# A change to a kernel

A Trainium2 kernel in raw Bass. Each change is traced through the code before it is run; then its result is given, and at the end why.

## The inputs

From the reference program:

~~~python
kernel_name = 'mk_vit_tower_cls_d2_tok_img1024_r4_108501'
~~~

The reference program's inputs, by name, type and shape:

~~~text
x: float32 [8, 1, 512, 256]
cls_tok: float32 [1, 1, 256]
L0_tok_w_qkv: float32 [768, 256]
L0_tok_b_qkv: float32 [768]
L0_tok_w_out: float32 [256, 256]
L0_tok_b_out: float32 [256]
L0_attn_W_alpha_w: float32 [256, 256]
L0_attn_W_alpha_b: float32 [256]
L0_attn_W_B_w: float32 [256, 256]
L0_attn_W_B_b: float32 [256]
L0_attn_W_C_w: float32 [256, 256]
L0_attn_W_C_b: float32 [256]
L0_attn_D_param: float32 [256]
L0_attn_ln_w: float32 [256]
L0_attn_ln_b: float32 [256]
L0_ffn_w1: float32 [1024, 256]
L0_ffn_conv_w: float32 [1024, 1, 3]
L0_ffn_conv_b: float32 [1024]
L0_ffn_w2: float32 [256, 1024]
L1_attn_W_in: float32 [1024, 256]
L1_attn_conv_w: float32 [512, 1, 4]
L1_attn_conv_b: float32 [512]
L1_attn_A_log: float32 [512, 16]
L1_attn_W_dt: float32 [512, 64]
L1_attn_b_dt: float32 [512]
L1_attn_W_B: float32 [16, 256]
L1_attn_W_C: float32 [16, 256]
L1_attn_W_out: float32 [256, 512]
L1_ffn_w_gate: float32 [1024, 256]
L1_ffn_w_up: float32 [1024, 256]
L1_ffn_w_down: float32 [256, 1024]
~~~

## The kernel

This version passes the check below. Parts that the changes do not touch are left out, as marked.

~~~python
from collections import namedtuple
from contextlib import ExitStack
import numpy as np
import concourse.bass as bass
from concourse import mybir
F32 = mybir.dt.float32
BF16 = mybir.dt.bfloat16
ALU = mybir.AluOpType
ACT = mybir.ActivationFunctionType
AX_X = mybir.AxisListType.X
B, S, D = 8, 512, 256
T = S + 1
P = 128
# ... lines 14 to 20 left out
DI, NS, DTR = 512, 16, 64
DT = DI // P
PAIR = 2
# ... lines 24 to 59 left out
GU_ORDER = ["G0", "G1"] + [n for c in range(HT - 2) for n in (f"G{c + 2}", f"U{c}")] + [f"U{HT - 2}", f"U{HT - 1}"]
# ... lines 61 to 69 left out
def plan_fills():
# ... lines 71 to 104 left out
    order.append(("first", 0))
# ... lines 106 to 162 left out
Ahead = namedtuple("Ahead", "full high rest mid low stacked")
def build(nc, x, w, scratch, out):
    with ExitStack() as ctx:
# ... lines 166 to 168 left out
        def signal(name):
            signals.append(ctx.enter_context(nc.semaphore(name)))
            return signals[-1]
# ... lines 172 to 186 left out
        first = sb("first", [P, PAIR, 32])
        b0 = sb("b0", [P, PAIR, NS, DT])
        wy0 = sb("wy0", [P, PAIR * KT])
        dx0 = sb("dx0", [P, PAIR, DT]); y0 = sb("y0", [P, DT, PAIR])
# ... lines 191 to 205 left out
        mid = sb("mid", [P, PAIR * 4 * DT * T])
# ... lines 207 to 210 left out
        mb = mid[:, 0:H * S].bitcast(BF16)
# ... lines 212 to 218 left out
        vaug = mid[:, H * S:H * S + PAIR * QT * H * 32].rearrange("p (b k h e) -> p b k h e", b=PAIR, k=QT, h=H)
        spare_v = [mid[:, H * S + n * S:H * S + n * S + S] for n in range(4)]
# ... lines 221 to 245 left out
        def mid2(p, n):
            o = p * 4 * DT * T + n * KT * T
            return mid[:, o:o + KT * T].rearrange("p (c t) -> p c t", c=KT)
        def mid1(p, n):
            o = p * 4 * DT * T + n * T
            return mid[:, o:o + T]
        def mid4(p, n):
            o = p * 4 * DT * T + n * DT * T
            return mid[:, o:o + DT * T].rearrange("p (c t) -> p c t", c=DT)
        def mid_bf(p, n, c):
            o = p * 4 * DT * T + n * KT * T
            return mid[:, o:o + c * T // 2 + c % 2].bitcast(BF16)[:, 0:c * T].rearrange("p (c t) -> p c t", c=c)
# ... lines 258 to 326 left out
        setup_pool = ctx.enter_context(nc.semaphore("setup_pool"))
        setup_dve = ctx.enter_context(nc.semaphore("setup_dve"))
        setup_act = ctx.enter_context(nc.semaphore("setup_act"))
        stored = ctx.enter_context(nc.semaphore("stored"))
        x_in = [ctx.enter_context(nc.semaphore(f"x_in{p}")) for p in range(PAIR)]
        at_first = Ahead(*[ctx.enter_context(nc.semaphore(f"at_first_{n}")) for n in Ahead._fields])
        n_ln, n_q = 5 * PAIR, 4 * PAIR
        full = [signal(f"slot{k}_full") for k in range(4)]
        qk_high = signal("qk_high")
        qk_rest = signal("qk_rest")
        ahead = Ahead(*[signal(f"ahead_{n}") for n in Ahead._fields])
        qk_mid = signal("qk_mid")
        qk_low = signal("qk_low")
        v_ready = signal("v_ready")
        pads = signal("pads")
        parts_stored = signal("parts_stored")
        stacked0 = [signal(f"stacked0{j}") for j in range(NG)]
        stacked1 = [signal(f"stacked1{j}") for j in range(NG)]
        unit_full = signal("unit_full")
        unit_free = signal("unit_free")
        nm_done = signal("nm_done")
        nm_stacked = signal("nm_stacked")
        st_full = signal("st_full")
        probs_ready = signal("probs_ready")
        pv_done = signal("pv_done")
        o_copied = signal("o_copied")
        l_shuffled = signal("l_shuffled")
        l_inverse = signal("l_inverse")
        o_steps = signal("o_steps")
        o_normed = signal("o_normed")
        l_steps = signal("l_steps")
        cls_ready = signal("cls_ready")
        ln_centered = signal("ln_centered")
        ln_squared = signal("ln_squared")
        ln_rstd = signal("ln_rstd")
        ln_normed = signal("ln_normed")
        affine = signal("affine")
        alpha_ready = signal("alpha_ready")
        u_ready = signal("u_ready")
        l0_scanned = signal("l0_scanned")
        h1_part = signal("h1_part")
        h1_ready = signal("h1_ready")
        absmax_part = signal("absmax_part")
        token_max = signal("token_max")
        rows_copied = signal("rows_copied")
        q_scale = signal("q_scale")
        q_scaled = signal("q_scaled")
        pool_scaled = signal("pool_scaled")
        q_first = signal("q_first")
        q_lifted = signal("q_lifted")
        q_ready = signal("q_ready")
        f_copied = signal("f_copied")
        f_pool = signal("f_pool")
        f_dve = signal("f_dve")
        f_mid = signal("f_mid")
        f_tap1 = signal("f_tap1")
        f_tap2 = signal("f_tap2")
        f_silu = signal("f_silu")
        res_scaled = signal("res_scaled")
        h_ready = signal("h_ready")
        m_tap0 = signal("m_tap0")
        m_tap = signal("m_tap")
        m_silu = signal("m_silu")
        z_silu = signal("z_silu")
        bc_split = signal("bc_split")
        sp_pre = signal("sp_pre")
        sp_act = signal("sp_act")
# ... lines 394 to 400 stand in the diff
        first_copied = signal("first_copied")
        first_state = signal("first_state")
        b_turned = signal("b_turned")
        dtx_full = signal("dtx_full")
        dtx_turned = signal("dtx_turned")
        diagonals = signal("diagonals")
        bx_full = signal("bx_full")
        decay = signal("decay")
        c_copied = signal("c_copied")
        b_used = signal("b_used")
        b_copied = signal("b_copied")
        b_pool = signal("b_pool")
        tail_pool = signal("tail_pool")
        tail_dve = signal("tail_dve")
        y_tail = signal("y_tail")
        scanned = signal("scanned")
        hc_ready = signal("hc_ready")
        y_summed = signal("y_summed")
        gated = signal("gated")
        w_full = signal("w_full")
        w_copied = signal("w_copied")
        w_first_full = signal("w_first_full")
        w_first = signal("w_first")
        h3_ready = signal("h3_ready")
        g_copied = signal("g_copied")
        g_pool = signal("g_pool")
        g_dve = signal("g_dve")
        g_silu = signal("g_silu")
        prod = signal("prod")
        prod_abs = signal("prod_abs")
        prod_max = signal("prod_max")
        half_max = signal("half_max")
        taps_ready = signal("taps_ready")
        raw_n = KT * HID
        raws = [big[:, o:o + raw_n] for o in (0, raw_n, 2 * W8, 2 * W8 + raw_n, 2 * W8 + 2 * raw_n)]
        CLAMPED = [8 + 5 + 2 + n for n in (3, 5, 7, 9, 10)]
        raw_w = [(w1, "w1"), (w2, "w2"), (wg, "wg"), (wu, "wu"), (wd, "wd")]
        qk_weights = [(wq, "wq"), (wk, "wk")]
        n_qk = len(qk_weights) + 1
        plain = [(wv, "wv"), (wo, "wo"), (wa, "wa"), (wB, "wB"), (wC, "wC"), (wx, "wx"),
                 (wz, "wz"), (wbc, "wbc"), (wout, "wout")]
        n_plain = len(plain) + 2
        wtot = psum[:, 2 * (1 - NEXT[0] % 2) * BANK:2 * (1 - NEXT[0] % 2) * BANK + 8]
        def heads_of(part, j):
            o = j % 2 * (P // 2)
            return scratch[part, j // 2, o:o + P // 2].rearrange("(d h) q -> d h q", d=HD)
        def col(name, k=0):
            return vec[:, VEC[name] + k:VEC[name] + k + 1]
        def q_of(q, p):
            return q * PAIR + p + 1
        def ln_of(q, p):
            return q_of(max(q - 1, 0), p)
        numbers = [sig.num for sig in signals]
        signal_range = range(min(numbers), max(numbers) + 1)
        def q_step(q, p, n):
            return PAIR * sum(Q_STEPS[:q]) + p * Q_STEPS[q] + n
        def q_inverse(q, p):
            return q_step(q, p, 4 if q == 3 else 2)
        readers = {}
        for p in range(PAIR):
            for q in (0, 2, 3, 4):
                readers[f"mean{q}", p] = (ln_centered, ln_of(q, p))
                readers[f"var{q}", p] = (ln_rstd, 2 * PAIR * max(q, 1) + (2 * p if q == 4 else p) + 1)
            for q in range(4):
                readers[f"T{q}", p] = (token_max, 2 * q_of(q, p))
                readers[f"I{q}", p] = (rows_copied, 2 * q_of(q, p) - 1)
                readers[f"S{q}", p] = (rows_copied, 2 * q_of(q, p))
# ... lines 468 to 475 left out
            for c in range(HT):
# ... lines 477 to 479 left out
                readers[f"G{c}", p] = (g_copied if c in POOL_G else g_dve, tile_count(POOL_G, p, c))
# ... lines 481 to 490 left out
        readers["first", 0] = (b_turned, 1)
# ... lines 492 to 502 left out
        def _(sp):
# ... lines 504 to 524 left out
            def stack_first(sems):
                for part, made in enumerate((sems.high, sems.mid, sems.low)):
# ... lines 527 to 532 left out
            def turn(i, last):
# ... lines 534 to 548 left out
                def stack_rest(j):
                    if j == NG // 2:
                        sp.wait_ge(at_first.mid, 4)
# ... lines 552 to 587 left out
        def _(pe):
# ... lines 589 to 600 left out
            def turn_products(i, last):
# ... lines 602 to 660 left out
                def token_rows(q, pairs=range(PAIR)):
                    for p in pairs:
                        if f"I{q}_{p}" in WARM:
                            warm(f"I{q}", p, WARM[f"I{q}_{p}"])
                        for name, which, step in (("I", 2, q_inverse(q, p)), ("S", 3, q_step(q, p, Q_STEPS[q]))):
# ... lines 666 to 668 left out
                            for c, (t0, n) in enumerate(CHUNKS):
                                mm = nc.tensor.matmul(o[:, t0:t0 + n], tok[0:n, p, which, c:c + 1].broadcast_to([n, P]),
# ... lines 671 to 809 left out
                        if s == CONV_LAG + PE_CONV[0]:
                            pe.wait_ge(taps_ready, 3 * len(PE_CONV) + 2 * PAIR)
                        pe.wait_ge(f_pool, tile_count(POOL_F, p, c))
                        convolve(p, c)
                for p in range(PAIR):
                    token_maxima(1, (p,))
                    token_rows(1, (p,))
                down_project(0, "g", w2)
                layer_norm(3, lambda p: hres[:, p])
                warm("d0", 0, WARM["LN3"])
                def step_products(p):
                    pe.wait_ge(ln_normed, q_of(3, p))
                    for c in range(DT):
                        fill(f"d{c}", p, [(wdt[:, c * P:(c + 1) * P], big_un(p)[:, 0])])
                def inputs(name, p):
                    wt, c = (wx if name[0] == "x" else wz), int(name[1])
                    fill(name, p, [(wt[:, k, c * P:(c + 1) * P], big_un(p)[:, k]) for k in range(KT)])
                step_products(0)
                for p in range(PAIR):
                    if p:
                        pe.wait_ge(ln_normed, q_of(3, p))
                    fill("bc", p, [(wbc[:, k], big_un(p)[:, k]) for k in range(KT)], rows=96)
                step_products(1)
                for c in range(DT):
                    inputs(f"x{c}", 0)
                slot_free("first", 0)
                pe.wait_ge(bc_first, 1)
                nc.tensor.matmul(flat_slot("first", 0)[:, 0:PAIR * 32], ones96[:, :],
                                 bc0[:, :, :].rearrange("p b r -> p (b r)"), start=True, stop=True)
                pe.wait_ge(bc_split, 6 * PAIR)
                for p in range(PAIR):
                    for q in range(QT):
                        o = PAIR * 32 + (QT * p + q) * NS
                        mm = nc.tensor.matmul(flat_slot("first", 0)[:, o:o + NS], bcp[:, p, 1 + q * P:1 + (q + 1) * P],
                                              sel[:, 0:NS], start=True, stop=True)
                mm.then_inc(full[FILLS["first", 0][0]], 1)
                for name, p in IN_ORDER:
                    inputs(name, p)
                pe.wait_ge(bc_split, 6 * PAIR)
                def spread_row(k, r, o):
                    return nc.tensor.matmul(o, sel[:, r:r + 1].broadcast_to([96, P]), bcp[:, k // NS, 1:T],
                                            start=True, stop=True)
                def spread_b(k):
                    if k:
                        pe.wait_ge(b_copied, k)
                    else:
                        pe.wait_ge(z_silu, LAST_Z)
                    spread_row(k, k % NS, b_psum).then_inc(b_spread, 1)
                def spread_c(k):
                    if k:
                        pe.wait_ge(c_copied, k)
                    else:
                        pe.wait_ge(w_first, 1)
                    if k and by_pe(k - 1):
                        pe.wait_ge(scanned, DT * k)
                    if k % NS == 2:
                        pe.wait_ge(dtx_turned, k // NS + 1)
                    spread_row(k, NS + k % NS, c_psum).then_inc(c_spread, 1)
                def add_y(k, c):
                    n = k % NS
                    if c == 0:
                        pe.wait_ge(hc_ready, k + 1)
                    if n == 0 and k:
                        pe.wait_ge(gated, c + 1)
                    mm = nc.tensor.matmul(y_psum[:, c], ident[:, :], st(1, k)[:, c], start=(n == 0), stop=(n == NS - 1))
                    if c == DT - 1:
# ... lines 876 to 882 stand in the diff
                    mm.then_inc(dtx_full, 1)
                def multiply_b(k):
                    pe.wait_ge(c_copied, k + 1)
                    pe.wait_ge(diagonals, QT * (PE_STEPS.index(k) + 1))
                    for q in range(QT):
                        mm = nc.tensor.matmul(c_parts[:, q], dtx_t(k // NS)[:, q], diagonal(k)[:, q], start=True, stop=True)
                    mm.then_inc(bx_full, 1)
                def project_first():
                    pe.wait_ge(z_silu, DT * PAIR)
                    pe.wait_ge(first_state, PAIR + 6)
                    for c in range(KT):
                        for k in range(DT):
                            mm = nc.tensor.matmul(c_psum[:, PAIR * c:PAIR * c + PAIR], wout[:, k, c * P:(c + 1) * P],
                                                  y0[:, k, :], start=(k == 0), stop=(k == DT - 1))
                    mm.then_inc(w_first_full, 1)
                def project(o, p, c):
                    for k in range(DT):
                        mm = nc.tensor.matmul(o, wout[:, k, c * P:(c + 1) * P], mid4(p, 0)[:, k, 1:T],
                                              start=(k == 0), stop=(k == DT - 1))
                    return mm
                spread_b(0)
                project_first()
                spread_b(1)
                spread_c(0)
                for k in range(PAIR * NS):
                    if k + 2 < PAIR * NS:
                        spread_b(k + 2)
                    if k % NS == 1:
                        turn_dtx(k // NS, k)
                    if k >= PAIR * NS - 2:
                        c = k - (PAIR * NS - 2)
                        if c:
                            pe.wait_ge(w_copied, 1)
                        else:
                            pe.wait_ge(b_copied, NS * PAIR)
                            pe.wait_ge(gated, DT)
                        project(b_psum, 0, c).then_inc(w_full, 1)
                    if k:
                        add_y(k - 1, 0)
                    if k + 1 < PAIR * NS:
                        spread_c(k + 1)
                    if k:
                        add_y(k - 1, 1)
                        add_y(k - 1, 2)
                    if by_pe(k + 1):
                        multiply_b(k + 1)
                    if k:
                        add_y(k - 1, 3)
                for n, c in enumerate(TAIL_ORDER):
                    if c < TAIL_DVE:
                        pe.wait_ge(tail_pool, c + 1)
                    else:
                        pe.wait_ge(tail_dve, c - TAIL_DVE + 1)
                    nc.tensor.matmul(y_psum[:, c], ident[:, :], st(1, PAIR * NS - 1)[:, c], start=False,
                                     stop=True).then_inc(y_tail, 1)
                def mean4(p):
                    pe.wait_ge(h3_ready, 3 * p + 3)
                    fill("mean4", p, [(mean_w[:, :], hres[:, p, k]) for k in range(KT)])
                def variance4(p):
                    pe.wait_ge(ln_squared, ln_of(4, p))
                    fill("var4", p, [(mean_w[:, :], mid2(p, 2)[:, k]) for k in range(KT)])
                def project_last(c):
                    slot_free(f"w{c}", 1)
                    project(flat_slot(f"w{c}", 1), 1, c).then_inc(full[FILLS[f"w{c}", 1][0]], 1)
                pe.wait_ge(scanned, DT * NS * PAIR)
                mean4(0)
# ... lines 949 to 958 left out
                for p in range(PAIR):
                    for n, name in enumerate(GU_ORDER):
# ... lines 961 to 967 left out
                        wt, c = (wg if name[0] == "G" else wu), int(name[1])
# ... lines 969 to 999 left out
        def _(act):
# ... lines 1001 to 1012 left out
            def mid_ahead(sems, k):
                act.wait_ge(sems.rest, k + 1)
                run(parts[0][:, 1, QK_PLACE[k]], rest0[k], ACT.Copy).then_inc(sems.mid, 1)
            def turn_functions(i, last):
# ... lines 1017 to 1130 left out
                def step_inputs(p):
                    for c in range(DT):
                        wait_full(act, f"d{c}", p)
                        run(mid4(p, 2)[:, c], slot(f"d{c}", p), ACT.Identity, bias=col("bdt", c)).then_inc(sp_pre, 1)
                def absolute(p):
                    act.wait_ge(sp_pre, DT * (p + 1))
                    run(mid4(p, 3), mid4(p, 2), ACT.Abs).then_inc(sp_act, 1)
                def exponential(p):
                    act.wait_ge(sp_act, 3 * p + 1)
                    run(mid4(p, 3), mid4(p, 3), ACT.Exp, scale=-1.0).then_inc(sp_act, 1)
                def logarithm(p):
                    act.wait_ge(sp_act, 3 * p + 2)
                    run(big4(p, 0), mid4(p, 3), ACT.Ln, bias=1.0).then_inc(sp_act, 1)
                def first_tap(p, c):
                    wait_full(act, f"x{c}", p)
                    run(mid4(p, 0)[:, c], slot(f"x{c}", p), ACT.Identity, bias=col("mb", c),
                                  scale=col("mw", 4 * c + 3)).then_inc(m_tap0, 1)
                def silu(p, c):
                    act.wait_ge(m_tap, 3 * (DT * p + c) + 3)
                    run(mid4(p, 0)[:, c], mid4(p, 0)[:, c], ACT.Silu).then_inc(m_silu, 1)
                def silu_z(p, c):
                    wait_full(act, f"z{c}", p)
                    run(mid4(p, 1)[:, c], slot(f"z{c}", p), ACT.Silu).then_inc(z_silu, 1)
# ... lines 1154 to 1164 left out
                wait_full(act, "first", 0)
                run(first[:, :, :].rearrange("p b r -> p (b r)"), flat_slot("first", 0)[:, 0:PAIR * 32],
                    ACT.Copy).then_inc(first_copied, 1)
                run(b_t.rearrange("p b q n -> p (b q n)"),
                    flat_slot("first", 0)[:, PAIR * 32:PAIR * 32 + PAIR * QT * NS], ACT.Copy).then_inc(b_turned, 1)
# ... lines 1170 to 1191 left out
                act.wait_ge(dt_ready, PAIR)
# ... lines 1193 to 1206 left out
                for p in range(PAIR):
                    for n in range(NS):
                        k = NS * p + n
                        for c in range(DT):
# ... lines 1211 to 1220 left out
                            run(decays(j), mid4(p, 2)[:, c, 1:T], ACT.Exp,
# ... lines 1222 to 1252 left out
                for s in range(PAIR * HT + 5):
# ... lines 1254 to 1258 left out
                    if s < PAIR * HT and c in POOL_G:
                        wait_full(act, f"G{c}", p)
                        run(big8(p, 0)[:, c], slot(f"G{c}", p), ACT.Copy).then_inc(g_copied, 1)
# ... lines 1262 to 1305 left out
        def _(dve):
# ... lines 1307 to 1309 left out
            def over_channels(row, tiles=KT):
                return row.unsqueeze(1).broadcast_to([P, tiles, T])
# ... lines 1312 to 1340 left out
            def low_ahead(sems, k):
                dve.wait_ge(sems.mid, k + 1)
# ... lines 1343 to 1366 left out
            def turn_vectors(i, last):
# ... lines 1368 to 1456 left out
                def add_v(p, c):
                    wait_full(dve, f"v{c}", p)
                    V.tensor_tensor(vaug[:, p, 2 * c:2 * c + 2, :, 0:HD],
                                    flat_slot(f"v{c}", p).rearrange("p (t h e) -> p t h e", t=2, h=H),
                                    bv[:, :].rearrange("p (h e) -> p h e", h=H).unsqueeze(1).broadcast_to(
# ... lines 1462 to 1583 left out
                    if s == HT + 5:
                        dve.wait_ge(f_silu, HT)
                        half_max_of(0, 1)
                    if s == 2 * HT + 2:
                        dve.wait_ge(f_silu, HT + 4)
                        half_max_of(1, 0)
                scales(1, 0)
                dve.wait_ge(f_silu, HT * PAIR)
                half_max_of(1, 1)
                scale_tiles(1, 0)
                scales(1, 1)
                round_tiles(1, 0)
                scale_tiles(1, 1)
                round_tiles(1, 1)
                add_ffn(0, "g")
                layer_norm(3, lambda p: hres[:, p])
                def split_bc(p):
                    ps, dst = slot("bc", p, 96), bcp[:, p, 0:T]
                    r1, r2 = big_sq(p)[0:96, 0], big_sq(p)[0:96, 1]
                    wait_full(dve, "bc", p)
                    V.tensor_copy(dst, ps).then_inc(bc_split, 1)
                    dve.wait_ge(bc_split, 6 * p + 1)
                    V.tensor_tensor(r1, ps, dst, ALU.subtract).then_inc(bc_split, 1)
                    dve.wait_ge(bc_split, 6 * p + 2)
                    V.tensor_copy(dst[32:64], r1[32:64]).then_inc(bc_split, 1)
                    V.tensor_copy(dst[64:96], r1[64:96]).then_inc(bc_split, 1)
                    dve.wait_ge(bc_split, 6 * p + 4)
                    V.tensor_tensor(r2[64:96], r1[64:96], dst[64:96], ALU.subtract).then_inc(bc_split, 1)
                    dve.wait_ge(bc_split, 6 * p + 5)
                    V.tensor_copy(dst[64:96], r2[64:96]).then_inc(bc_split, 1)
                def round_up(p):
                    dve.wait_ge(sp_act, 3 * p + 2)
                    affine2(big4(p, 1), mid4(p, 3), 1.0, 1.0, ALU.add, ALU.subtract).then_inc(sp_round, 1)
                def taps(p, c):
                    k = DT * p + c
                    dve.wait_ge(m_tap0, k + 1)
                    xp, acc = slot(f"x{c}", p), mid4(p, 0)[:, c]
                    for n in range(1, 4):
                        if n > 1:
                            dve.wait_ge(m_tap, 3 * k + n - 1)
                        V.scalar_tensor_tensor(out=acc[:, n:T], in0=xp[:, 0:T - n], scalar=col("mw", 4 * c + 3 - n),
                                               in1=acc[:, n:T], op0=ALU.mult, op1=ALU.add).then_inc(m_tap, 1)
                def step_sizes(p):
                    flat = mid4(p, 2).rearrange("p c t -> p (c t)")
                    dve.wait_ge(sp_sum, 2 * p + 2)
                    V.scalar_tensor_tensor(out=flat, in0=flat, scalar=0.0,
                                                       in1=big4(p, 1).rearrange("p c t -> p (c t)"),
                                                       op0=ALU.max, op1=ALU.add).then_inc(dt_ready, 1)
                split_bc(0)
                split_bc(1)
                dve.wait_ge(bc_split, 6 * PAIR)
                V.tensor_tensor(bc0[:, :, :], sel[:, :].unsqueeze(1).broadcast_to([96, PAIR, 32]),
                                bcp[:, :, 0:1].broadcast_to([96, PAIR, 32]), ALU.mult).then_inc(bc_first, 1)
                round_up(0)
                for c in range(DT):
                    taps(0, c)
                step_sizes(0)
                round_up(1)
                for c in range(DT):
                    taps(1, c)
                dve.wait_ge(first_copied, 1)
                for p in range(PAIR):
                    V.tensor_tensor(bxc0[:, p], first[:, p, 0:NS], first[:, p, NS:2 * NS], ALU.mult).then_inc(
                        first_state, 1)
                dve.wait_ge(first_state, PAIR)
                V.tensor_reduce(s0[:, :], bxc0[:, :, :], AX_X, ALU.add).then_inc(first_state, 1)
# ... lines 1650 to 1672 stand in the diff
                    dve.wait_ge(y_summed, NS)
                    V.tensor_tensor(mid4(0, 0)[:, c, 1:T], y_psum[:, c], mid4(0, 1)[:, c, 1:T],
                                    ALU.mult).then_inc(gated, 1)
                def add_first(p):
                    V.tensor_tensor(hres[:, p, :, 0], hres[:, p, :, 0],
                                    wy0[:, :].rearrange("p (c b) -> p b c", b=PAIR)[:, p], ALU.add).then_inc(
                        h3_ready, 1)
                def add_output(p, c, a):
                    V.tensor_tensor(hres[:, p, c, 1:T], hres[:, p, c, 1:T], a, ALU.add).then_inc(h3_ready, 1)
                def finish_scan():
                    k = PAIR * NS - 1
                    dve.wait_ge(c_copied, k + 1)
                    dve.wait_ge(y_summed, k - 1)
                    for c in range(TAIL_DVE, DT):
                        dve.wait_ge(scanned, DT * k + c + 1)
                        V.tensor_tensor(st(1, k)[:, c], st(0, k)[:, c], c_psum, ALU.mult).then_inc(tail_dve, 1)
                    dve.wait_ge(w_first, 1)
                    add_first(0)
                    dve.wait_ge(w_copied, 1)
                    add_output(0, 0, mid1(0, 10)[:, 1:T])
                    dve.wait_ge(w_full, 2)
                    add_output(0, 1, b_psum)
                    for n, c in enumerate(TAIL_ORDER):
                        dve.wait_ge(y_tail, n + 1)
# ... lines 1697 to 1702 stand in the diff
                                           in1=mid4(p, 1)[:, :, 0], op0=ALU.mult, op1=ALU.mult).then_inc(first_state, 1)
                dve.wait_ge(first_state, PAIR + 6)
                for k in range(PAIR * NS):
                    p, n = divmod(k, NS)
                    if k and k + 1 < PAIR * NS:
                        spread(k + 1)
                    dve.wait_ge(b_used, k + 1)
                    for c in range(DT):
                        dve.wait_ge(decay, DT * k + c + 1)
                        if c == b_dve(k):
                            dve.wait_ge(b_pool, k + 1)
                        bx = st(0, k)[:, c]
                        if c >= b_end(k):
                            dve.wait_ge(bx_full, PE_STEPS.index(k) + 1)
                            bx = c_psum
                        V.tensor_tensor_scan(st(0, k)[:, c], decays(DT * k + c), bx, b0[:, p, n, c:c + 1],
                                             ALU.mult, ALU.add).then_inc(scanned, 1)
                        if k == 0 and c == 1:
                            spread(1)
                        if k == NS + 1:
                            gate(c)
                finish_scan()
                def centre4(p):
                    wait_full(dve, "mean4", p)
                    V.tensor_tensor(mid2(p, 0), hres[:, p], over_channels(slot("mean4", p)), ALU.subtract).then_inc(
                        ln_centered, 1)
                def normalise4(p):
                    dve.wait_ge(ln_rstd, 8 * PAIR + 2 * p + 2)
                    V.tensor_tensor(mid2(p, 0), mid2(p, 0), over_channels(mid1(p, 14)), ALU.mult).then_inc(ln_normed, 1)
                    dve.wait_ge(ln_normed, q_of(4, p))
                    absmax(2, p, mid2(p, 0))
                centre4(0)
                add_first(1)
                wait_full(dve, "w0", 1)
                add_output(1, 0, flat_slot("w0", 1))
                normalise4(0)
                wait_full(dve, "w1", 1)
                add_output(1, 1, flat_slot("w1", 1))
                scales(2, 0)
                centre4(1)
                quantise(2, 0, mid2(0, 0), mid2(0, 2), mid_bf(0, 1, 2))
                normalise4(1)
                for s in range(PAIR * HT + 6):
                    if s == AT_T2:
                        scales(2, 1)
                    if s == AT_I2 + 1:
                        quantise(2, 1, mid2(1, 0), mid2(1, 2), mid_bf(1, 1, 2))
                    if s == AT_T3:
                        scales(3, 0)
                    p, c = divmod(s, HT)
                    if s < PAIR * HT and c not in POOL_G:
                        dve.wait_ge(rows_copied, 2 * q_of(2, p))
                        wait_full(dve, f"G{c}", p)
                        V.tensor_tensor(big8(p, 0)[:, c], slot(f"G{c}", p), mid1(p, 9), ALU.mult).then_inc(g_dve, 1)
                    p, c = divmod(s - 3, HT)
                    if 0 <= p < PAIR:
                        wait_full(dve, f"U{c}", p)
                        dve.wait_ge(g_silu, HT * p + c + 1)
                        V.tensor_tensor(big8(p, 1)[:, c], slot(f"U{c}", p), big8(p, 0)[:, c], ALU.mult).then_inc(
                            prod, 1)
                    p, c = divmod(s - 6, HT)
                    if 0 <= p < PAIR and c:
                        running_max(p, c)
                scale_tiles(3, 0)
                scales(3, 1)
                round_tiles(3, 0)
                if not last:
# ... lines 1770 to 1776 left out
                add_ffn(1, "y", (0,))
                if not last:
                    for k in range(2, 4):
                        low_ahead(ahead, k)
                add_ffn(1, "y", (1,))
                dve.wait_ge(h_ready, 4 * PAIR)
                dve.drain().then_inc(dve_done, 1)
            with dve.Fori(0, TURNS - 1) as i:
                turn_vectors(i, False)
            turn_vectors(TURNS - 1, True)
        @block.gpsimd
        def _(pool):
            G = nc.gpsimd
            G.memset(ident[:, :], 0.0).then_inc(setup_pool, 1)
            G.memset(sel[:, :], 0.0).then_inc(setup_pool, 1)
            pool.wait_ge(setup_pool, 2)
            G.affine_select(out=ident[:, :], in_=ident[:, :], compare_op=ALU.not_equal, fill=1.0, base=0,
                            pattern=[[-1, P]], channel_multiplier=1).then_inc(setup_pool, 1)
            for c in range(3):
                pool.wait_ge(setup_pool, 3 + c)
                G.affine_select(out=sel[:, :], in_=sel[:, :], compare_op=ALU.not_equal, fill=1.0, base=-32 * c,
                                pattern=[[-1, 32]], channel_multiplier=1).then_inc(setup_pool, 1)
            pool.wait_ge(setup_dve, SETUP_DVE)
            with pool.Fori(0, TURNS) as i:
                pool.wait_ge(turn_start, i + 1)
                pool.nop(nofuse=True)
                G.memset(stacks[ROWS_MAX:KROWS, :, 1].rearrange("p j h q -> p j (h q)"), 1.0).then_inc(pads, 1)
                pool.wait_ge(pads, 1)
                G.memset(vaug[:, :, :, :, HD:32].rearrange("p b k h e -> p (b k h) e"), 1.0).then_inc(pads, 1)
                for k, c in enumerate(QK_PLACE):
                    pool.wait_ge(qk_mid, k + 1)
                    G.tensor_tensor(parts[1][:, 2, c], qkf[:, c], parts[1][:, 1, c], ALU.subtract).then_inc(qk_low, 1)
                for g in range(DVE_NORM):
                    pool.wait_ge(l_inverse, 2 * g + 2)
                    r = normed(g)
                    G.tensor_tensor(lsum[:, :], lsum[:, :], r, ALU.mult).then_inc(o_steps, 1)
                    pool.wait_ge(o_steps, 3 * g + 1)
                    G.tensor_scalar(lsum[:, :], lsum[:, :], -1.0, 2.0, ALU.mult, ALU.add).then_inc(o_steps, 1)
                    G.tensor_tensor(r, osb[:, :], r, ALU.mult).then_inc(o_steps, 1)
                    pool.wait_ge(o_steps, 3 * g + 3)
                    G.tensor_tensor(r, r, lsum[:, :], ALU.mult).then_inc(o_normed, 1)
                for p in range(PAIR):
                    if p == 0:
                        pool.wait_ge(pv_done, NGRP)
                    G.memset(mid2(p, 3)[:, :, 0:1], 0.0).then_inc(pads, 1)
                pool.wait_ge(unit_full, UNITS["O", PAIR - 1, 1] + 1)
                for c in PE_CONV:
                    for k in range(3):
                        G.tensor_scalar(tap(c, k), ident[:, :], col("cw", 3 * c + k), 0.0, ALU.mult, ALU.add).then_inc(
                            taps_ready, 1)
                for p in range(PAIR):
                    for columns in pad_columns(p):
                        G.memset(columns, 0.0).then_inc(taps_ready, 1)
                for p in range(PAIR):
                    pool.wait_ge(rows_copied, 2 * q_of(0, p))
                    for c in POOL_F:
                        pool.wait_ge(f_copied, tile_count(POOL_F, p, c))
                        G.tensor_tensor(big8(p, 0)[:, c], big8(p, 0)[:, c], mid1(p, 9), ALU.mult).then_inc(f_pool, 1)
                for p in range(PAIR):
                    pool.wait_ge(rows_copied, 2 * q_of(1, p) - 1)
                    G.tensor_tensor(
                        big8(p, 0)[:, DVE_TILES:], big8(p, 1)[:, DVE_TILES:],
                        mid1(p, 8).unsqueeze(1).broadcast_to([P, HT - DVE_TILES, T]), ALU.mult).then_inc(pool_scaled, 1)
                for p in range(PAIR):
                    e, u1 = mid4(p, 3), big4(p, 1)
                    pool.wait_ge(sp_round, p + 1)
                    G.tensor_tensor(u1, e, u1, ALU.subtract).then_inc(sp_sum, 1)
# ... lines 1844 to 1853 stand in the diff
                        pool.wait_ge(hc_ready, k - 2)
# ... lines 1855 to 1861 stand in the diff
                    pool.wait_ge(scanned, DT * (k + 1))
                    pool.wait_ge(c_copied, k + 1)
                    if k >= 2:
                        pool.wait_ge(y_summed, k - 1)
                    G.tensor_tensor(st(1, k), st(0, k), c_row(k).unsqueeze(1).broadcast_to([P, DT, S]), ALU.mult).then_inc(
                        hc_ready, 1)
                    if k + 2 < PAIR * NS:
                        spread_pool(k + 2)
                k = PAIR * NS - 1
                pool.wait_ge(c_copied, k + 1)
                pool.wait_ge(y_summed, k - 1)
                for c in range(TAIL_DVE):
                    pool.wait_ge(scanned, DT * k + c + 1)
                    G.tensor_tensor(st(1, k)[:, c], st(0, k)[:, c], c_row(k), ALU.mult).then_inc(tail_pool, 1)
                for p in range(PAIR):
                    pool.wait_ge(rows_copied, 2 * q_of(2, p))
                    for c in POOL_G:
                        pool.wait_ge(g_copied, tile_count(POOL_G, p, c))
                        G.tensor_tensor(big8(p, 0)[:, c], big8(p, 0)[:, c], mid1(p, 9), ALU.mult).then_inc(g_pool, 1)
                for p in range(PAIR):
                    pool.wait_ge(rows_copied, 2 * q_of(3, p) - 1)
                    G.tensor_tensor(
                        big8(p, 0)[:, DVE_TILES:], big8(p, 1)[:, DVE_TILES:],
                        mid1(p, 8).unsqueeze(1).broadcast_to([P, HT - DVE_TILES, T]), ALU.mult).then_inc(pool_scaled, 1)
                pool.wait_ge(pool_scaled, 2 * PAIR)
                pool.drain().then_inc(pool_done, 1)
_WEIGHTS = ["w1", "w2", "wg", "wu", "wd", "wq", "wk", "wv", "wo", "wa", "wB", "wC", "wx", "wz", "wbc", "wout", "wdt",
            "vec", "bv"]
def kernel(**inputs):
    import numpy as _np
    import concourse.bacc as _bacc
    from concourse import mybir as _mybir
    from concourse.bass_utils import run_bass_kernel_spmd as _run
    a = {k: _np.asarray(v) for k, v in inputs.items()}
    qkv = a["L0_tok_w_qkv"].reshape(H, 3, HD, D)
    bqkv = a["L0_tok_b_qkv"].reshape(H, 3, HD)
    def by_feature(m):
        return m.reshape(NG, HG, HD, -1).transpose(0, 2, 1, 3).reshape(D, -1)
    w_out = a["L0_tok_w_out"].T.reshape(NG, HG, HD, D)
    wo = _np.zeros((NG, HG, 32, D), _np.float32)
    wo[:, :, :HD] = w_out
    wB, wC = a["L1_attn_W_B"], a["L1_attn_W_C"]
    cols = {
        "bq": by_feature(bqkv[:, 0]).reshape(KT, P).T, "bk": by_feature(bqkv[:, 1]).reshape(KT, P).T,
        "bo": a["L0_tok_b_out"].reshape(KT, P).T,
        "lnw": a["L0_attn_ln_w"].reshape(KT, P).T, "lnb": a["L0_attn_ln_b"].reshape(KT, P).T,
        "ba": a["L0_attn_W_alpha_b"].reshape(KT, P).T, "bB": a["L0_attn_W_B_b"].reshape(KT, P).T,
        "bC": a["L0_attn_W_C_b"].reshape(KT, P).T, "Dp": a["L0_attn_D_param"].reshape(KT, P).T,
        "cls": a["cls_tok"].reshape(KT, P).T,
        "cw": a["L0_ffn_conv_w"].reshape(HT, P, 3).transpose(1, 0, 2).reshape(P, -1),
        "cb": a["L0_ffn_conv_b"].reshape(HT, P).T,
        "mw": a["L1_attn_conv_w"].reshape(DT, P, 4).transpose(1, 0, 2).reshape(P, -1),
        "mb": a["L1_attn_conv_b"].reshape(DT, P).T, "bdt": a["L1_attn_b_dt"].reshape(DT, P).T,
        "alog": a["L1_attn_A_log"].reshape(DT, P, NS).transpose(1, 0, 2).reshape(P, -1),
    }
    ws = {
        "w1": a["L0_ffn_w1"].T, "w2": a["L0_ffn_w2"].T, "wg": a["L1_ffn_w_gate"].T, "wu": a["L1_ffn_w_up"].T,
        "wd": a["L1_ffn_w_down"].T,
        "wq": by_feature(qkv[:, 0]).T, "wk": by_feature(qkv[:, 1]).T, "wv": qkv[:, 2].reshape(D, D).T,
        "wo": wo.reshape(NG * P, D),
        "wa": a["L0_attn_W_alpha_w"].T, "wB": a["L0_attn_W_B_w"].T, "wC": a["L0_attn_W_C_w"].T,
        "wx": a["L1_attn_W_in"][:DI].T, "wz": a["L1_attn_W_in"][DI:].T,
        "wbc": _np.concatenate([wB, wC] * 3).T, "wout": a["L1_attn_W_out"].T, "wdt": _np.concatenate([a["L1_attn_W_dt"].T, _np.zeros((P - DTR, DI), _np.float32)]),
        "vec": _np.concatenate([cols[n] for n in VEC], axis=1),
        "bv": _np.broadcast_to(bqkv[:, 2].reshape(1, D), (P, D)),
    }
    nc = _bacc.Bacc("TRN2", target_bir_lowering=False, num_devices=1)
# ... lines 1929 to 1940 left out
~~~

## The check

Each version is built for the chip and then run in the instruction-level simulator with its race detector on. The run must end, and the outputs must be finite and agree with the reference within bounds. A version can fail by a data race, a semaphore race, a deadlock, NaN or inf, wrong values, a read of memory that it has not written, or a refusal by the build. The simulator fills memory that was never written with NaN and refuses most reads of bytes that still belong to an earlier tile.

## Change 1, to the kernel above

~~~diff
--- before.py
+++ after.py
@@ -394,7 +394,7 @@
         sp_round = signal("sp_round")
         sp_sum = signal("sp_sum")
         dt_ready = signal("dt_ready")
-        dtx_ready = signal("dtx_ready")
+        dtx_ready = [signal(f"dtx_ready{p}") for p in range(PAIR)]
         b_spread = signal("b_spread")
         c_spread = signal("c_spread")
         bc_first = signal("bc_first")
@@ -876,7 +876,7 @@
                         mm.then_inc(y_summed, 1)
                 def turn_dtx(p, k):
                     pe.wait_ge(c_copied, k + 1)
-                    pe.wait_ge(dtx_ready, p + 1)
+                    pe.wait_ge(dtx_ready[p], 1)
                     for q in range(QT):
                         mm = nc.tensor.transpose(c_parts[:, q], mid4(p, 3)[:, DT - 1, 1 + q * P:1 + (q + 1) * P],
                                                  ident[:, :])
@@ -1650,23 +1650,13 @@
                 step_sizes(1)
                 dve.wait_ge(dt_ready, 1)
                 dve.wait_ge(m_silu, DT)
-                V.tensor_tensor(mid4(0, 3), mid4(0, 2), mid4(0, 0), ALU.mult).then_inc(dtx_ready, 1)
-                dve.wait_ge(dt_ready, PAIR)
-                dve.wait_ge(m_silu, DT * PAIR)
-                both = mid[:, :].rearrange("p (b n c t) -> p b n c t", b=PAIR, n=4, c=DT)
-                V.tensor_tensor(dx0[:, :, :], both[:, :, 2, :, 0], both[:, :, 0, :, 0], ALU.mult).then_inc(
-                    first_state, 1)
-                dve.wait_ge(first_state, PAIR + 2)
-                for p in range(PAIR):
-                    V.tensor_tensor(b0[:, p], dx0[:, p].unsqueeze(1).broadcast_to([P, NS, DT]),
-                                    first[:, p, 0:NS].unsqueeze(2).broadcast_to([P, NS, DT]), ALU.mult).then_inc(
-                                        first_state, 1)
+                V.tensor_tensor(mid4(0, 3), mid4(0, 2), mid4(0, 0), ALU.mult).then_inc(dtx_ready[0], 1)
                 def spread(k):
                     dve.wait_ge(b_spread, k + 1)
                     if k >= 3:
                         dve.wait_ge(hc_ready, k - 2)
                     m = b_dve(k)
-                    dve.wait_ge(dtx_ready, k // NS + 1)
+                    dve.wait_ge(dtx_ready[k // NS], 1)
                     V.tensor_tensor(st(0, k)[:, 0:m], mid4(k // NS, 3)[:, 0:m, 1:T],
                                     b_psum.unsqueeze(1).broadcast_to([P, m, S]), ALU.mult).then_inc(b_used, 1)
                 def gate(c):
@@ -1697,6 +1687,16 @@
                         V.tensor_tensor(mid4(PAIR - 1, 0)[:, c, 1:T], y_psum[:, c], mid4(PAIR - 1, 1)[:, c, 1:T],
                                         ALU.mult).then_inc(gated, 1)
                 spread(0)
+                dve.wait_ge(dt_ready, PAIR)
+                dve.wait_ge(m_silu, DT * PAIR)
+                both = mid[:, :].rearrange("p (b n c t) -> p b n c t", b=PAIR, n=4, c=DT)
+                V.tensor_tensor(dx0[:, :, :], both[:, :, 2, :, 0], both[:, :, 0, :, 0], ALU.mult).then_inc(
+                    first_state, 1)
+                dve.wait_ge(first_state, PAIR + 2)
+                for p in range(PAIR):
+                    V.tensor_tensor(b0[:, p], dx0[:, p].unsqueeze(1).broadcast_to([P, NS, DT]),
+                                    first[:, p, 0:NS].unsqueeze(2).broadcast_to([P, NS, DT]), ALU.mult).then_inc(
+                                        first_state, 1)
                 dve.wait_ge(z_silu, DT * PAIR)
                 for p in range(PAIR):
                     V.scalar_tensor_tensor(out=y0[:, :, p], in0=dx0[:, p], scalar=s0[:, p:p + 1],
@@ -1844,10 +1844,9 @@
                     pool.wait_ge(sp_act, 3 * p + 3)
                     pool.wait_ge(sp_sum, 2 * p + 1)
                     G.tensor_tensor(u1, big4(p, 0), u1, ALU.add).then_inc(sp_sum, 1)
-                pool.wait_ge(first_state, PAIR + 4)
                 pool.wait_ge(dt_ready, PAIR)
                 pool.wait_ge(m_silu, DT * PAIR)
-                G.tensor_tensor(mid4(1, 3), mid4(1, 2), mid4(1, 0), ALU.mult).then_inc(dtx_ready, 1)
+                G.tensor_tensor(mid4(1, 3), mid4(1, 2), mid4(1, 0), ALU.mult).then_inc(dtx_ready[1], 1)
                 def spread_pool(k):
                     m = b_dve(k)
                     if k >= 3:
@@ -1855,7 +1854,7 @@
                     pool.wait_ge(b_copied, k + 1)
                     G.tensor_tensor(st(0, k)[:, m:b_end(k)], mid4(k // NS, 3)[:, m:b_end(k), 1:T],
                                     b_row(k).unsqueeze(1).broadcast_to([P, b_end(k) - m, S]), ALU.mult).then_inc(b_pool, 1)
-                pool.wait_ge(dtx_ready, PAIR)
+                pool.wait_ge(dtx_ready[0], 1)
                 spread_pool(0)
                 spread_pool(1)
                 for k in range(PAIR * NS - 1):
~~~

### Trace

1. The hunks in order.
   - Signal list: `dtx_ready` becomes two semaphores, one per `p`.
   - PE `turn_dtx`: waits `dtx_ready[p]` at 1.
   - DVE: the product into `mid4(0, 3)` increments `dtx_ready[0]`. The `dx0` and `b0` block leaves this place with its waits. `spread` waits `dtx_ready[k // NS]`.
   - DVE: the same block reappears after `spread(0)` and before the `z_silu` wait.
   - Pool: `pool.wait_ge(first_state, PAIR + 4)` is gone, and the product into `mid4(1, 3)` increments `dtx_ready[1]`.
   - Pool: the wait before `spread_pool(0)` becomes `dtx_ready[0]` at 1.

2. Declaration. `signal` appends each semaphore, and `signal_range` runs from the lowest to the highest number. Both new ones are made between `dt_ready` and `b_spread`, so they fall inside that range. One extra semaphore is used. The Trainium skill's overview page gives 256 per core. The printed list holds roughly 130 names, though some declarations are left out, so nothing printed points at exhaustion. Every printed use is converted: `turn_dtx`, `spread`, two increments and the Pool wait.

3. Values per turn. `dtx_ready[0]` has one producer, the DVE product, and reaches 1. `dtx_ready[1]` has one producer, the Pool product, and reaches 1. Formerly two engines incremented one semaphore, and the removed `first_state` wait forced DVE first. Does its removal let a wait for pair 0 be met by pair 1's increment? No: the semaphores are now distinct, and each wait names its producer.

4. Pool product, its inputs. It reads `mid4(1, 2)` and `mid4(1, 0)`. `dt_ready` at 2 means `step_sizes(1)` has completed, since it is the second increment and both come from DVE. `m_silu` at 8 covers the last ScalarE `silu(1, 3)`. Neither depended on the removed wait.

5. Pool product, its output. Could an old reader of `mid4(1, 3)` still be active? The old data is the exponential.
   - ScalarE `logarithm(1)` gives `sp_act` 6, and Pool waited `sp_act, 3 * p + 3` = 6.
   - DVE `round_up(1)` gives `sp_round` 2, waited with `p + 1` = 2.
   - Pool's own subtraction gives `sp_sum` 3, waited with `2 * p + 1` = 3.

   All old readers are finished.

6. Pool product against the moved DVE block, now possibly concurrent. `dx0` reads `both[:, :, 2, :, 0]` and `both[:, :, 0, :, 0]`, that is column 0 of regions n=2 and n=0 for both pairs. Pool writes region n=3 of pair 1, which starts after region n=2 of pair 1. Even the whole span from the first to the last element of either read ends before it. The other accesses shared by the two are reads. `b0` and `dx0` are buffers of their own, and Pool does not touch them. No overlap.

7. `first_state` count on DVE. Two `bxc0` products give 2; the reduction gives 3; `dx0` gives 4, and the wait `PAIR + 2` = 4 follows it; two `b0` products give 5 and 6; two `y0` operations give 7 and 8. `PAIR + 6` = 8 is awaited by DVE before the scan and by PE in `project_first`. The order of increments is unchanged. `y0` reads `dx0` and `s0`, both covered by the wait at 4. The first scan reads `b0[:, 0, 0, c:c + 1]` after the wait at 8, so the per-partition operand is complete.

8. Can `spread(0)` ahead of the block deadlock? It waits `b_spread` 1 and `dtx_ready[0]` 1. The second was incremented just before on DVE. The first comes from PE `spread_b(0)`, which waits `z_silu, LAST_Z` after the input projections. `project_first`, the PE reader of `first_state`, stands after `spread_b(0)`. The slots feeding those projections are released by taps, silus and the ScalarE reads that increment `sp_pre` and `b_turned`, and all DVE taps precede `spread(0)`. Pool no longer waits on `first_state`, so it does not hold anything either. ScalarE lines between the silus and the decays are left out; the printed one waits `dt_ready, PAIR`, met by then. No cycle appears.

9. Can `spread(0)` or the early Pool spreads overwrite what the moved block reads? They write `st(0, 0)` and `st(0, 1)`, whose definition is left out. The four regions of `mid` are live: x, z, step sizes and their product, for both pairs, used by gating and decays later. Scan state placed over them would destroy data the passing version reads afterwards. `first` is separate through `sb("first", ...)`. The moved block reads only that, its own `dx0` and `mid` columns. In `mid4(1, 0)` and `mid4(0, 0)` the later gates write only `1:T`, and column 0 is untouched by them.

10. Pool spreads for pair 0. `spread_pool(0)` and `spread_pool(1)` read `mid4(0, 3)`, written by DVE. `dtx_ready[0]` at 1 is exactly that completion, and `b_copied` at 1 and 2 covers `b_row`. `step_sizes(1)` has finished through `dt_ready` 2, so its read of `big4(1, 1)` is done before Pool writes scan buffers, even without the removed wait.

11. Pool spreads for pair 1: the former wait at `PAIR` covered Pool's own product as well; the new one does not. Is `mid4(1, 3)` complete when `spread_pool(16)` reads it? That call stands in trip k=14, after `pool.wait_ge(scanned, DT * (k + 1))` = 60. Scans 0 to 14 waited `b_pool` at `k + 1`, whose first increment is `spread_pool(0)`, issued behind the product on Pool. The Trainium skill's GPSIMD page warns that consecutive Pool instructions are no barrier between cores, but says each core starts the next instruction after finishing its share and that completion needs all eight. So completion of `spread_pool(0)` implies that the product completed, and the `scanned` wait brings that fact back to Pool. The partitions read are also each core's own. The missing direct wait closes by this chain. Last call, `spread_pool(31)` at k=29, waits `scanned` 120: stronger still.

12. Other pair-1 readers. DVE `spread(16)`, issued in trip k=15, waits `dtx_ready[1]` at 1. PE `turn_dtx(1, 17)` waits the same before its transposes. `spread(1)` to `spread(15)` and `turn_dtx(0, 1)` use index 0. The maximum index is 31 // 16 = 1, inside the list. `multiply_b` reads transposed data behind `diagonals`, which is not changed here.

13. Legality. The moved instructions keep their operands, and the Pool operand is in SBUF. The end of the turn is unaffected: Pool drains before `pool_done`, and both DVE and Pool have made their single increment long before.

14. Weighing. No fault survives. The riskiest access is `spread_pool(16)` reading `mid4(1, 3)` without a direct wait on `dtx_ready[1]`; it is closed by `pool.wait_ge(scanned, DT * (k + 1))` together with the scan's `dve.wait_ge(b_pool, k + 1)`. The residual risk is aliasing of scan buffers in left-out lines, and a race detector that credits less than queue completion. The forecast is that the version passes.

Verdict before the run: it passes the check (chance of passing: 86 in 100).

### Result

The version passed the check. It also gave the right result on a Trainium2 chip.

## Why change 1 passed

A near version failed with a semaphore race:

~~~text
SemaphoreRace: DVE (I-8071) waits for semaphore $202 dtx_ready >= 1, which can be met by DVE (I-8068) (incremented it to 1) and also by Pool (I-10324) (incremented it to 2): on hardware the wait may pass after either.
~~~

From that version to this one:

~~~diff
--- before.py
+++ after.py
@@ -395,5 +395,5 @@
         sp_sum = signal("sp_sum")
         dt_ready = signal("dt_ready")
-        dtx_ready = signal("dtx_ready")
+        dtx_ready = [signal(f"dtx_ready{p}") for p in range(PAIR)]
         b_spread = signal("b_spread")
         c_spread = signal("c_spread")
@@ -877,5 +877,5 @@
                 def turn_dtx(p, k):
                     pe.wait_ge(c_copied, k + 1)
-                    pe.wait_ge(dtx_ready, p + 1)
+                    pe.wait_ge(dtx_ready[p], 1)
                     for q in range(QT):
                         mm = nc.tensor.transpose(c_parts[:, q], mid4(p, 3)[:, DT - 1, 1 + q * P:1 + (q + 1) * P],
@@ -1651,5 +1651,5 @@
                 dve.wait_ge(dt_ready, 1)
                 dve.wait_ge(m_silu, DT)
-                V.tensor_tensor(mid4(0, 3), mid4(0, 2), mid4(0, 0), ALU.mult).then_inc(dtx_ready, 1)
+                V.tensor_tensor(mid4(0, 3), mid4(0, 2), mid4(0, 0), ALU.mult).then_inc(dtx_ready[0], 1)
                 def spread(k):
                     dve.wait_ge(b_spread, k + 1)
@@ -1657,5 +1657,5 @@
                         dve.wait_ge(hc_ready, k - 2)
                     m = b_dve(k)
-                    dve.wait_ge(dtx_ready, k // NS + 1)
+                    dve.wait_ge(dtx_ready[k // NS], 1)
                     V.tensor_tensor(st(0, k)[:, 0:m], mid4(k // NS, 3)[:, 0:m, 1:T],
                                     b_psum.unsqueeze(1).broadcast_to([P, m, S]), ALU.mult).then_inc(b_used, 1)
@@ -1847,5 +1847,5 @@
                 pool.wait_ge(dt_ready, PAIR)
                 pool.wait_ge(m_silu, DT * PAIR)
-                G.tensor_tensor(mid4(1, 3), mid4(1, 2), mid4(1, 0), ALU.mult).then_inc(dtx_ready, 1)
+                G.tensor_tensor(mid4(1, 3), mid4(1, 2), mid4(1, 0), ALU.mult).then_inc(dtx_ready[1], 1)
                 def spread_pool(k):
                     m = b_dve(k)
@@ -1855,5 +1855,5 @@
                     G.tensor_tensor(st(0, k)[:, m:b_end(k)], mid4(k // NS, 3)[:, m:b_end(k), 1:T],
                                     b_row(k).unsqueeze(1).broadcast_to([P, b_end(k) - m, S]), ALU.mult).then_inc(b_pool, 1)
-                pool.wait_ge(dtx_ready, PAIR)
+                pool.wait_ge(dtx_ready[0], 1)
                 spread_pool(0)
                 spread_pool(1)
~~~

The easiest break is the order of two producers. Pair 0's product comes from DVE and pair 1's from Pool. The original made Pool wait `pool.wait_ge(first_state, PAIR + 4)`; those increments stood behind DVE's product, so DVE's was always the first.

The near version had dropped that wait but kept one `dtx_ready`. The message names DVE (I-8071) waiting for 1, which DVE (I-8068) or Pool (I-10324) could meet. The wait is likely the one in `spread(0)`, where `k // NS + 1` is 1. With Pool first, it could pass before `mid4(0, 3)` is complete.

Here `dtx_ready[0]` is incremented only by the DVE product and `dtx_ready[1]` only by the Pool product. Each wait for 1 therefore has one producer per turn. The rule comes from the message: a wait must not be one that can be met by one increment and also by another, so that it may pass after either.

Pool's wait now covers pair 0 only. `spread_pool(16)` reads `mid4(1, 3)` in trip k=14 after `scanned` reaches 60. That leads back through DVE's `dve.wait_ge(b_pool, k + 1)` to a completed `spread_pool(0)`, queued behind the product on Pool. The cores also read only partitions they wrote themselves.

The moved block reads column 0 of regions 0 and 2, while Pool writes region 3 of pair 1.

The trace in hindsight. The forecast was right. Step 3 decided it: distinct semaphores give each wait one producer, and it identified the removed `first_state` wait as what had ordered the two increments. Steps 6 and 11 closed the overlap and the missing Pool wait on pair 1. The counts recompute: `first_state` 4, 6 and 8, `sp_act` 6, `sp_sum` 3, `scanned` 60 and 120.

Steps 8, 9 and 11 leaned on left-out lines: the ScalarE part, the definition of `st`, and `b_dve`, which decides where the scan waits for `b_pool`. The pass settles for the simulator that these hide no deadlock or reported race; the chip run shows a right result there too.

To carry over. When a change removes a wait that also ordered two engines' increments of one semaphore, check whether each remaining wait on it can be met by the other engine's increment. One semaphore per producer removes that doubt, but every consumer must then wait for, or be ordered behind, the producer whose data it reads.
